# Paired-head K and Q projections with DMA spreading across partitions, and a new ScalarE order of exponentials and copies

A Trainium2 kernel in raw Bass, reviewed for correctness before it was run.

## The reference

~~~python
import numpy as np
import jax
import jax.numpy as jnp
def _softmax(x, axis=-1):
    return jax.nn.softmax(x, axis=axis)
def _gelu(x):
    return jax.nn.gelu(x, approximate=True)
def _silu(x):
    return jax.nn.silu(x)
def _sigmoid(x):
    return jax.nn.sigmoid(x)
def _layernorm(x, axis=-1, eps=1e-05):
    m = jnp.mean(x, axis=axis, keepdims=True)
    v = jnp.var(x, axis=axis, keepdims=True)
    return (x - m) / jnp.sqrt(v + eps)
def _scatter_add(tgt, idx, src, axis=0):
    return tgt.at[idx].add(src)
def _segment_sum(src, seg, n):
    return jax.ops.segment_sum(src, seg, n)
kernel_name = 'mk_adj_resnorm_d2_adj_r2_9e34f1'
def setup_inputs(seed: int=0):
    np.random.seed(seed)
    _w = jnp.asarray
    def _rec_inputs():
        import jax
        import jax.numpy as jnp
        _gk = jax.random.key(seed)
        x = -0.0005207 + 1.001 * jax.random.normal(jax.random.fold_in(_gk, 1), (4096, 256), jnp.float32)
        _w = (1.0 + jnp.arange(4096, dtype=jnp.float32)) ** (-0.5)
        _w = _w / _w.mean()
        _pij = jnp.clip(0.00195312 * _w[:, None] * _w[None, :], 0.0, 1.0)
        _a = jax.random.uniform(jax.random.fold_in(_gk, 2), (4096, 4096)) < _pij
        _af = _a.astype(jnp.float32)
        adj = _af
        return (x, adj)
    x, adj = _rec_inputs()
    def _L0_gnn_setup():
        import jax, jax.numpy as jnp
        import numpy as np
        N = 2048
        INPUT_DIM = 256
        KEY_DIM = 64
        OUT_DIM = 256
        N_HEADS = 8
        IDENTITY_BIAS = 0.01
        MASK_VAL = 1e+16
        def _xavier(key, shape, gain=np.sqrt(2.0)):
            std = gain * np.sqrt(2.0 / (shape[-2] + shape[-1]))
            return jax.random.normal(key, shape, dtype=jnp.float32) * np.float32(std)
        key = jax.random.key(seed)
        kx, ka, kk, kq, kv, ko = jax.random.split(key, 6)
        node_matrix = jax.random.normal(kx, (N, INPUT_DIM), dtype=jnp.float32)
        adjacency_matrix = jax.random.bernoulli(ka, 0.01, (N, N)).astype(jnp.float32)
        Wks = _xavier(kk, (N_HEADS, INPUT_DIM, KEY_DIM))
        Wqs = _xavier(kq, (N_HEADS, INPUT_DIM, KEY_DIM))
        Wvs = _xavier(kv, (N_HEADS, INPUT_DIM, KEY_DIM))
        Wo = _xavier(ko, (N_HEADS, KEY_DIM, OUT_DIM))
        return {'node_matrix': node_matrix, 'adjacency_matrix': adjacency_matrix, 'Wks': Wks, 'Wqs': Wqs, 'Wvs': Wvs, 'Wo': Wo}
    _L0_gnn_all = _L0_gnn_setup()
    _L0_gnn_in = {k: v for k, v in _L0_gnn_all.items() if k in ('Wks', 'Wqs', 'Wvs', 'Wo')}
    del _L0_gnn_all
    def _L1_gnn_setup():
        import jax, jax.numpy as jnp
        import numpy as np
        N = 8192
        F_IN = 256
        F_OUT = 256
        key = jax.random.key(seed)
        k = jax.random.split(key, 6)
        h = jax.random.normal(k[0], (N, F_IN), dtype=jnp.float32)
        adj = jax.random.uniform(k[1], (N, N), dtype=jnp.float32)
        W_neigh = jax.random.normal(k[2], (F_OUT, F_IN), dtype=jnp.float32) * (1.0 / np.sqrt(F_IN))
        b_neigh = jax.random.normal(k[3], (F_OUT,), dtype=jnp.float32) * 0.01
        W_self = jax.random.normal(k[4], (F_OUT, F_IN), dtype=jnp.float32) * (1.0 / np.sqrt(F_IN))
        b_self = jax.random.normal(k[5], (F_OUT,), dtype=jnp.float32) * 0.01
        return {'h': h, 'adj': adj, 'W_neigh': W_neigh, 'b_neigh': b_neigh, 'W_self': W_self, 'b_self': b_self}
    _L1_gnn_all = _L1_gnn_setup()
    _L1_gnn_in = {k: v for k, v in _L1_gnn_all.items() if k in ('W_neigh', 'b_neigh', 'W_self', 'b_self')}
    del _L1_gnn_all
    return {'x': x, 'adj': adj, 'L0_gnn_Wks': _L0_gnn_in['Wks'], 'L0_gnn_Wqs': _L0_gnn_in['Wqs'], 'L0_gnn_Wvs': _L0_gnn_in['Wvs'], 'L0_gnn_Wo': _L0_gnn_in['Wo'], 'L1_gnn_W_neigh': _L1_gnn_in['W_neigh'], 'L1_gnn_b_neigh': _L1_gnn_in['b_neigh'], 'L1_gnn_W_self': _L1_gnn_in['W_self'], 'L1_gnn_b_self': _L1_gnn_in['b_self']}
def reference(x, adj, L0_gnn_Wks, L0_gnn_Wqs, L0_gnn_Wvs, L0_gnn_Wo, L1_gnn_W_neigh, L1_gnn_b_neigh, L1_gnn_W_self, L1_gnn_b_self):
    import jax
    import jax.numpy as jnp
    def _L0_gnn_ref(node_matrix, adjacency_matrix, Wks, Wqs, Wvs, Wo):
        import jax, jax.numpy as jnp
        import numpy as np
        N = 2048
        INPUT_DIM = 256
        KEY_DIM = 64
        OUT_DIM = 256
        N_HEADS = 8
        IDENTITY_BIAS = 0.01
        MASK_VAL = 1e+16
        def _xavier(key, shape, gain=np.sqrt(2.0)):
            std = gain * np.sqrt(2.0 / (shape[-2] + shape[-1]))
            return jax.random.normal(key, shape, dtype=jnp.float32) * np.float32(std)
        n = node_matrix.shape[0]
        kd = Wks.shape[-1]
        eye = jnp.eye(n, dtype=node_matrix.dtype)
        adj = jnp.maximum(adjacency_matrix, eye)
        q = jnp.einsum('nd,hdk->hnk', node_matrix, Wqs)
        k = jnp.einsum('nd,hdk->hnk', node_matrix, Wks)
        v = jnp.einsum('nd,hdk->hnk', node_matrix, Wvs)
        scores = jnp.einsum('hqk,hmk->hqm', q, k) * kd ** (-0.5)
        scores = scores + IDENTITY_BIAS * eye - MASK_VAL * (1.0 - adj)
        att = jax.nn.softmax(scores, axis=-1)
        return jnp.einsum('hqm,hmk,hko->qo', att, v, Wo)
    def _L1_gnn_ref(h, adj, W_neigh, b_neigh, W_self, b_self):
        import jax, jax.numpy as jnp
        import numpy as np
        N = 8192
        F_IN = 256
        F_OUT = 256
        deg = jnp.sum(adj, axis=1, keepdims=True) + 1e-05
        adj_norm = adj / deg
        h_neigh = adj_norm @ h
        out = h_neigh @ W_neigh.T + b_neigh + h @ W_self.T + b_self
        return jax.nn.relu(out)
    x = _layernorm(x + _L0_gnn_ref(x, adj, L0_gnn_Wks, L0_gnn_Wqs, L0_gnn_Wvs, L0_gnn_Wo), axis=-1)
    x = _layernorm(x + _L1_gnn_ref(x, adj, L1_gnn_W_neigh, L1_gnn_b_neigh, L1_gnn_W_self, L1_gnn_b_self), axis=-1)
    return x
_drawn_inputs = setup_inputs
def setup_inputs(seed=0):
    import zlib
    import numpy as np
    out = dict(_drawn_inputs(seed))
    spreads = {}
    factors = {'L1_gnn_b_neigh': 8.0, 'L1_gnn_b_self': 8.0}
    for name, (base, spread) in spreads.items():
        noise = np.random.default_rng([zlib.crc32(name.encode()), seed]).standard_normal(out[name].shape)
        drawn = base * np.exp(spread * noise) if base else spread * noise
        out[name] = jnp.asarray(drawn.astype(out[name].dtype))
    for name, factor in factors.items():
        out[name] = (out[name] * factor).astype(out[name].dtype)
    return out
~~~

## The kernel before

This version passed the check below.

Parts that the change does not touch are left out, as marked.

~~~python
from contextlib import ExitStack
import concourse.bass as bass
from concourse import mybir
P = 128
CHUNK = 1024
SUB = 512
LN_EPS = 1e-5
DEG_EPS = 1e-5
MASK_VAL = 1e16
IDENTITY_BIAS = 0.01
LOWEST = -3.0e38
ALU = mybir.AluOpType
ACT = mybir.ActivationFunctionType
AX = mybir.AxisListType
F32 = mybir.dt.float32
F16 = mybir.dt.float16
def gnn_two_layers(nc, x, adj, Wks, Wqs, Wvs, Wo, W_neigh, b_neigh, W_self, b_self, out):
    N, D = x.shape
    H, _, KD = Wks.shape
    T = N // P
    DC = D // P
    NC = N // CHUNK
    NS = N // SUB
    BS = SUB // P
    SCALE = float(KD) ** -0.5
    HH = H // 2
    NPT = 4
    Q_HEADS = (3, 4, 7)
    assert 2 * KD == P and D == 2 * P and NC == 4 and NS == 8 and H == 8
    scratch = nc.dram_tensor("x_plus_attention", [N, D], F32, kind="Internal").ap()
    with ExitStack() as ctx:
        def sb(name, shape, dt):
            return ctx.enter_context(nc.sbuf_tensor(name, shape, dt))
        def sem(name):
            return ctx.enter_context(nc.semaphore(name))
        kstack = sb("kstack", [P, H, N], F16)
        vstack = sb("vstack", [P, H, T, P], F16)
        prob = sb("prob", [P, 2, N], F32)
        mask = sb("mask", [P, 2, N], F32)
        probT = sb("probT", [P, NPT, BS, 2, P], F16)
        q_hi = sb("q_hi", [P, H, P], F16)
        q_lo = sb("q_lo", [P, H, P], F16)
        wq = sb("wq", [P, DC, H, KD], F32)
        wreg = sb("wreg", [P, H, D], F32)
        x_tile = sb("x_tile", [P, D], F32)
        xT_tile = sb("xT_tile", [P, DC, P], F32)
        y_tile = sb("y_tile", [P, D], F32)
        head_parts = sb("head_parts", [P, 2, P], F32)
        head_out = sb("head_out", [P, P], F32)
        diag = sb("diag", [P, P], F32)
        diag_pos = sb("diag_pos", [P, P], F32)
        ident = sb("ident", [P, P], F32)
        not_ident = sb("not_ident", [P, P], F32)
        chunk_max = sb("chunk_max", [P, 2, NC], F32)
        neg_max = sb("neg_max", [P, 2], F32)
        chunk_sum = sb("chunk_sum", [P, 2, NC], F32)
        row_sum = sb("row_sum", [P, 1], F32)
        inv_sum = sb("inv_sum", [P, 1], F32)
        landing, addmask = mask[:, 0, :], mask[:, 1, :]
        x_all = prob[:, :, :].rearrange("p a n -> p (a n)").rearrange("p (t d) -> p t d", d=D)
        xT_all = mask
        wflat = wreg[:, :, :].rearrange("p h d -> p (h d)")
        wk = wflat[:, 0:DC * H * KD].rearrange("p (c h k) -> p c h k", c=DC, h=H)
        wv = wflat[:, DC * H * KD:2 * DC * H * KD].rearrange("p (c h k) -> p c h k", c=DC, h=H)
        kflat = kstack[:, :, :].rearrange("p h n -> p (h n)")
        vflat = vstack[:, :, :, :].rearrange("p h t k -> p (h t k)")
        h32 = kflat[:, 0:2 * T * D].bitcast(F32).rearrange("p (t d) -> p t d", d=D)
        self_term = kflat[:, 2 * T * D:4 * T * D].bitcast(F32).rearrange("p (t d) -> p t d", d=D)
        hsplit = vflat[:, 0:2 * T * D].rearrange("p (t s d) -> p t s d", t=T, s=2)
        adj16 = [vflat[:, 2 * T * D + i * N:2 * T * D + (i + 1) * N] for i in range(2)]
        adjT = [vflat[:, 2 * T * D + (2 + i) * N:2 * T * D + (3 + i) * N] for i in range(2)]
        pflat = prob[:, :, :].rearrange("p a n -> p (a n)")
        def carve(first, *shape):
            n = 1
# ... lines 75 to 78 left out
        w_raw = [carve(0, 2, D), carve(512, 2, D)]
        wT = [carve(1024, DC, D), carve(1536, DC, D)]
        bias_bc = [carve(2048, D), carve(2304, D)]
        bias_sum = carve(2560, D)
        hT = carve(2816, DC, P)
        stats = carve(3072, T, 6)
        mean_var = carve(3264, T, 2)
# ... lines 86 to 88 left out
        h_neigh = [carve(3904 + i * D, D) for i in range(2)]
        hnT = [carve(4416 + i * D, DC, P) for i in range(2)]
        z = [carve(4928 + i * D, D) for i in range(2)]
        o_tile = [carve(5440 + i * D, D) for i in range(2)]
# ... lines 93 to 99 left out
        deg_raw = [carve(5990 + i, 1) for i in range(2)]
        ident16 = carve(6016, P // 2).bitcast(F16)
        banks = ctx.enter_context(nc.psum_tensor("banks", [P, 8, 512], F32))
        score_ps = [banks[:, 2 * i:2 * i + 2, :] for i in range(2)]
        turn_ps = [banks[:, 4 + i, :] for i in range(3)]
        av_ps = banks[:, 7, 0:2 * P]
        def bank_of(h, use):
            before = sum(q < h for q in Q_HEADS)
            late = int(h in Q_HEADS)
            place = {"project": 4, "queries": 7}.get(use)
            if place is None:
                place = use if use < 4 else use + 1 if use < 6 else use + 1 + late
            return turn_ps[((NS + 1) * h + before + place) % 3]
        assert (H * (NS + 1) + len(Q_HEADS)) % 3 == 0
        x_loaded, wkv_loaded, wq_loaded, wo_loaded = (
            sem("x_loaded"), sem("wkv_loaded"), sem("wq_loaded"), sem("wo_loaded"))
        xtile_loaded, adj_loaded, y_stored = sem("xtile_loaded"), sem("adj_loaded"), sem("y_stored")
        const_ready, const_step = sem("const_ready"), sem("const_step")
        xT_filled, xT_emptied = sem("xT_filled"), sem("xT_emptied")
        kv_filled, kv_hi, kv_lo = sem("kv_filled"), sem("kv_hi"), sem("kv_lo")
        scores_ready, masked_ready, neg_max_ready = (
            sem("scores_ready"), sem("masked_ready"), sem("neg_max_ready"))
        exp_ready, transposed = sem("exp_ready"), sem("transposed")
        hi_ready, lo_ready, av_done = sem("hi_ready"), sem("lo_ready"), sem("av_done")
        parts_ready, head_ready, projected, y_added = (
            sem("parts_ready"), sem("head_ready"), sem("projected"), sem("y_added"))
        sum_ready, inv_ready = sem("sum_ready"), sem("inv_ready")
        xT_made, xT_ready = sem("xT_made"), sem("xT_ready")
        q_made, q_hi_ready, q_lo_ready = sem("q_made"), sem("q_hi_ready"), sem("q_lo_ready")
        pool_step, mask_ready = sem("pool_step"), sem("mask_ready")
        y_loaded, y_last_loaded, w1_loaded = sem("y_loaded"), sem("y_last_loaded"), sem("w1_loaded")
        adj1_loaded = [sem(f"adj1_loaded_{i}") for i in range(2)]
        out_stored = [sem(f"out_stored_{i}") for i in range(2)]
        stats_ready, mv_ready, std_ready, inv_std_ready, normed = (
            sem("stats_ready"), sem("mv_ready"), sem("std_ready"), sem("inv_std_ready"), sem("normed"))
        eps_ready, bias_ready, ident16_ready = sem("eps_ready"), sem("bias_ready"), sem("ident16_ready")
        h_hi_ready, h_lo_ready = sem("h_hi_ready"), sem("h_lo_ready")
        wT_made, wT_ready = sem("wT_made"), sem("wT_ready")
        hT_made, hT_ready, self_made, self_ready = (
            sem("hT_made"), sem("hT_ready"), sem("self_made"), sem("self_ready"))
        adj16_ready, adjT_made, adjT_by_act, adjT_by_dve = (
            sem("adj16_ready"), sem("adjT_made"), sem("adjT_by_act"), sem("adjT_by_dve"))
        agg_done, agg_lo_ready, deg_ready, inv_deg_ready, h_neigh_ready = (
            sem("agg_done"), sem("agg_lo_ready"), sem("deg_ready"), sem("inv_deg_ready"),
            sem("h_neigh_ready"))
        hnT_made, hnT_ready, lin_done, z_step = (
            sem("hnT_made"), sem("hnT_ready"), sem("lin_done"), sem("z_step"))
        std1_ready, out_ready = sem("std1_ready"), sem("out_ready")
        adj_rows = adj.rearrange("(t p) m -> t p m", p=P)
        x_rows = x.rearrange("(t p) d -> t p d", p=P)
# ... lines 150 to 152 left out
        def wait_apart(eng, semaphore, value):
            eng.wait_ge(semaphore, value)
            eng.nop(nofuse=True)
        @block.sync
        def _(sp):
            sp.dma_start(x_all, x.rearrange("(t p) d -> p t d", p=P)).then_inc(x_loaded, 16)
            for c in range(DC):
                sp.dma_start(wk[:, c], Wks[:, c * P:(c + 1) * P, :].rearrange("h p k -> p h k")
                             ).then_inc(wkv_loaded, 16)
                sp.dma_start(wv[:, c], Wvs[:, c * P:(c + 1) * P, :].rearrange("h p k -> p h k")
                             ).then_inc(wkv_loaded, 16)
                sp.dma_start(wq[:, c], Wqs[:, c * P:(c + 1) * P, :].rearrange("h p k -> p h k")
                             ).then_inc(wq_loaded, 16)
            sp.dma_start(x_tile[:, :], x_rows[0]).then_inc(xtile_loaded, 16)
            sp.wait_ge(kv_filled, H * NS + T)
            sp.dma_start(landing, adj_rows[0]).then_inc(adj_loaded, 16)
            for half in range(2):
                sp.dma_start(wreg[half * KD:(half + 1) * KD], Wo.rearrange("h k o -> k h o")
                             ).then_inc(wo_loaded, 16)
            def next_tile(t):
                sp.wait_ge(mask_ready, t * NC + NC)
                sp.dma_start(landing, adj_rows[t + 1]).then_inc(adj_loaded, 16)
            def store_tile(t):
                sp.wait_ge(y_added, t * H + H)
                sp.dma_start(scratch_rows[t], y_tile[:, :]).then_inc(y_stored, 16)
            def next_x(t):
                sp.wait_ge(y_added, t * H + 1)
                sp.dma_start(x_tile[:, :], x_rows[t + 1]).then_inc(xtile_loaded, 16)
            next_tile(0)
            next_x(0)
            with sp.Fori(1, T - 1) as t:
                next_tile(t)
                store_tile(t - 1)
                next_x(t)
            store_tile(T - 2)
            sp.wait_ge(transposed, (T * H - 1) * NS)
            for i, (w, b) in enumerate(((W_self, b_self), (W_neigh, b_neigh))):
                sp.dma_start(w_raw[i], w.rearrange("(c p) f -> p c f", p=P)).then_inc(w1_loaded, 16)
                sp.dma_start(bias_bc[i], b.rearrange("(a f) -> a f", a=1).broadcast_to([P, D])
                             ).then_inc(w1_loaded, 16)
            sp.wait_ge(scores_ready, T * H * NC)
            sp.wait_ge(y_stored, 16 * (T - 1))
            sp.dma_start(h32[:, 0:T - 1, :], scratch[0:(T - 1) * P, :].rearrange("(t p) d -> p t d", p=P)
                         ).then_inc(y_loaded, 16)
            sp.wait_ge(mask_ready, T * NC)
            sp.dma_start(mask[:, 0, :], adj_rows[0]).then_inc(adj1_loaded[0], 16)
            store_tile(T - 1)
# ... lines 200 to 220 left out
        def _(pool):
# ... lines 222 to 229 left out
            POOL_STEPS = NC + 5
            def prepare_mask(t, c):
                cols = slice(c * CHUNK, (c + 1) * CHUNK)
                if c == 0:
                    wait_apart(pool, adj_loaded, 16 * t + 16)
                pool.tensor_scalar(landing[:, cols], landing[:, cols], -1.0, None, ALU.add
                                   ).then_inc(pool_step, 1)
            def mask_diagonal(t):
# ... lines 238 to 252 left out
            def write_mask(t, c):
                if c == 0:
                    wait_apart(pool, pool_step, POOL_STEPS * (t + 1))
                cols = slice(c * CHUNK, (c + 1) * CHUNK)
                pool.tensor_scalar(addmask[:, cols], landing[:, cols], MASK_VAL, None, ALU.mult
                                   ).then_inc(mask_ready, 1)
            def sum_parts(g):
# ... lines 260 to 267 left out
            def tile(t, first=False, last=False):
                for h in range(H):
# ... lines 270 to 275 left out
                    if h == 6 and not last:
                        for c in range(NC):
                            wait_apart(pool, masked_ready, (t * H + H - 1) * NC + c + 1)
                            write_mask(t + 1, c)
            tile(0, first=True)
            with pool.Fori(1, T - 1) as t:
                tile(t)
            tile(T - 1, last=True)
            sum_parts(T * H - 1)
        @block.tensor
        def _(pe):
            pe.wait_ge(const_ready, 1)
            pe.wait_ge(x_loaded, 16)
            for n in range(DC * T // BS):
                if n >= 8:
                    pe.wait_ge(xT_emptied, n - 7)
                for b in range(BS):
                    blk = n * BS + b
                    mm = pe.transpose(banks[:, n % 8, b * P:(b + 1) * P],
                                      x_all[:, blk % T, (blk // T) * P:(blk // T + 1) * P], ident[:, :])
                mm.then_inc(xT_filled, 1)
            pe.wait_ge(xT_emptied, DC * T // BS)
            pe.wait_ge(wkv_loaded, 16 * 2 * DC)
            n = 0
            for h in range(H):
                for m in range(NS):
                    if n >= 8:
                        pe.wait_ge(kv_lo, n - 7)
                    for half in range(2):
                        for c in range(DC):
                            mm = pe.matmul(banks[half * KD:(half + 1) * KD, n % 8, :], wk[:, c, h, :],
                                           xT_all[:, c, m * SUB:(m + 1) * SUB],
                                           start=(c == 0), stop=(c == DC - 1))
                    mm.then_inc(kv_filled, 1)
                    n += 1
            for t in range(T):
                pe.wait_ge(kv_lo, n - 7)
                for c in range(DC):
                    mm = pe.matmul(banks[:, n % 8, :], xT_all[:, c, t * P:(t + 1) * P],
                                   wv[:, c].rearrange("p h k -> p (h k)"),
                                   start=(c == 0), stop=(c == DC - 1))
                mm.then_inc(kv_filled, 1)
                n += 1
            pe.wait_ge(kv_lo, n)
            pe.wait_ge(wq_loaded, 16 * DC)
            pe.wait_ge(wo_loaded, 32)
            def make_xT(t):
                bank = bank_of(Q_HEADS[0], "queries")
                pe.wait_ge(xtile_loaded, 16 * t + 16)
                for c in range(DC):
                    mm = pe.transpose(bank[:, c * P:(c + 1) * P], x_tile[:, c * P:(c + 1) * P], ident[:, :])
                mm.then_inc(xT_made, 1)
            def make_q(t, part):
                bank = bank_of(Q_HEADS[1 + part], "queries")
                pe.wait_ge(xT_ready, t + 1)
                for j in range(HH):
                    for c in range(DC):
                        for half in range(2):
                            mm = pe.matmul(bank[half * KD:(half + 1) * KD, j * P:(j + 1) * P],
                                           wq[:, c, part * HH + j, :], xT_tile[:, c, :],
                                           start=(c == 0), stop=(c == DC - 1), skip_group_check=True)
                mm.then_inc(q_made, 1)
            def scores(g, h, c, t):
                if c == 0 and h % HH == 0:
                    pe.wait_ge(q_lo_ready, 2 * t + h // HH + 1)
                if not (isinstance(g, int) and g == 0 and c < 2):
                    pe.wait_ge(masked_ready, g * NC + c - 1)
                for part, q in enumerate((q_hi, q_lo)):
                    for b in range(CHUNK // SUB):
                        mm = pe.matmul(score_ps[c % 2][:, b, :], q[:, h, :],
                                       kstack[:, h, c * CHUNK + b * SUB:c * CHUNK + (b + 1) * SUB],
                                       start=(part == 0), stop=(part == 1), skip_group_check=True)
                mm.then_inc(scores_ready, 1)
            def turn(g, h, s):
                if s % 2 == 0:
                    pe.wait_ge(exp_ready, g * NC + s // 2 + 1)
                bank = bank_of(h, s)
                for b in range(BS):
                    m = s * BS + b
                    mm = pe.transpose(bank[:, b * P:(b + 1) * P], prob[:, h % 2, m * P:(m + 1) * P],
                                      ident[:, :])
                mm.then_inc(transposed, 1)
            def values(g, h, s):
                pe.wait_ge(lo_ready, g * NS + s + 1)
                for b in range(BS):
                    m = s * BS + b
# ... lines 362 to 365 left out
            def project(g, h):
                pe.wait_ge(head_ready, g + 1)
                mm = pe.matmul(bank_of((h + 1) % H, "project")[:, 0:D], head_out[:, :], wreg[:, h, :],
                               start=True, stop=True)
                mm.then_inc(projected, 1)
            make_xT(0)
# ... lines 372 to 375 left out
            def tile(t, first=False, last=False):
                for h in range(H):
# ... lines 378 to 381 left out
                    ph = (h - 1) % H
                    late = h in Q_HEADS
                    if ahead:
                        scores(g + 1, nh, 0, nt)
                    if before and ph in Q_HEADS and not (last and h > 0):
                        n = Q_HEADS.index(ph)
                        if n == 0:
                            pe.wait_ge(xT_ready, t + 2)
                        else:
                            pe.wait_ge(q_lo_ready, 2 * t + 2 + n if n == 1 else 2 * t + 2)
                    turn(g, h, 0)
                    if before:
# ... lines 394 to 407 left out
                    if before:
                        project(g - 1, ph)
                    pe.wait_ge(lo_ready, g * NS + 3)
                    turn(g, h, 4)
                    values(g, h, 2)
                    pe.wait_ge(lo_ready, g * NS + 4)
                    turn(g, h, 5)
                    values(g, h, 3)
# ... lines 416 to 424 left out
                    if late:
                        pe.wait_ge(lo_ready, g * NS + 5)
                    turn(g, h, 6)
                    values(g, h, 4)
                    if late:
                        pe.wait_ge(lo_ready, g * NS + 6)
                    turn(g, h, 7)
                    values(g, h, 5)
# ... lines 433 to 463 left out
            def turn_adj(t, i, k):
                if k == 0:
                    pe.wait_ge(adj16_ready, t + 1)
                if not (isinstance(t, int) and t == 0):
                    pe.wait_ge(adjT_by_act if k % 2 == 0 else adjT_by_dve, 2 * t + k // 2 - 1)
                bank = banks[:, k, :].bitcast(F16)
                for b in range(8):
                    m = 8 * k + b
                    mm = pe.transpose(bank[:, b * P:(b + 1) * P], adj16[i][:, m * P:(m + 1) * P],
                                      ident16[:, :])
                mm.then_inc(adjT_made, 1)
            def aggregate(t, i, k):
                pe.wait_ge(adjT_by_act if k % 2 == 0 else adjT_by_dve, 2 * t + k // 2 + 1)
                for b in range(8):
                    m = 8 * k + b
                    mm = pe.matmul(banks[:, 4 + i, :], adjT[i][:, m * P:(m + 1) * P],
                                   hsplit[:, m].rearrange("p s d -> p (s d)"),
                                   start=(m == 0), stop=(m == T - 1))
                if k == 3:
                    mm.then_inc(agg_done, 1)
            def turn_neigh(t, i):
                pe.wait_ge(h_neigh_ready, t + 1)
                for c in range(DC):
                    mm = pe.transpose(banks[:, 6, c * P:(c + 1) * P], h_neigh[i][:, c * P:(c + 1) * P],
                                      ident[:, :])
                mm.then_inc(hnT_made, 1)
            def linear(t, i):
                pe.wait_ge(hnT_ready, t + 1)
                for c in range(DC):
                    mm = pe.matmul(banks[:, 7, 0:D], hnT[i][:, c, :], wT[1][:, c, :],
                                   start=(c == 0), stop=(c == DC - 1))
                mm.then_inc(lin_done, 1)
            pe.wait_ge(self_ready, T)
# ... lines 497 to 500 left out
            def pair(t2, first=False, last=False):
                for i in range(2):
# ... lines 503 to 505 left out
                    for k in range(4):
# ... lines 507 to 513 left out
                        if k == 2 and before:
                            linear(t - 1, 1 - i)
            pair(0, first=True)
            with pe.Fori(1, T // 2 - 1) as t2:
                pair(t2)
            pair(T // 2 - 1, last=True)
            turn_neigh(T - 1, 1)
            linear(T - 1, 1)
        @block.scalar
        def _(act):
            for n in range(DC * T // BS):
                act.wait_ge(xT_filled, n + 1)
                blk = n * BS
                act.activation(xT_all[:, blk // T, (blk % T) * P:(blk % T + BS) * P], banks[:, n % 8, :],
                               ACT.Copy).then_inc(xT_emptied, 1)
            n = 0
            for h in range(H):
                for m in range(NS):
                    act.wait_ge(kv_filled, n + 1)
                    act.activation(kstack[:, h, m * SUB:(m + 1) * SUB], banks[:, n % 8, :], ACT.Copy
                                   ).then_inc(kv_hi, 1)
                    n += 1
            for t in range(T):
                act.wait_ge(kv_filled, n + 1)
                act.activation(vstack[:, :, t, 0:KD], banks[:, n % 8, :].rearrange("p (h k) -> p h k", h=H),
                               ACT.Copy).then_inc(kv_hi, 1)
                n += 1
            def copy_xT(t):
                act.wait_ge(xT_made, t + 1)
                act.activation(xT_tile[:, :, :].rearrange("p c q -> p (c q)"),
                               bank_of(Q_HEADS[0], "queries")[:, 0:D], ACT.Copy).then_inc(xT_ready, 1)
            def high_q(t, part):
                act.wait_ge(q_made, 2 * t + part + 1)
                act.activation(q_hi[:, part * HH:(part + 1) * HH, :].rearrange("p h q -> p (h q)"),
                               bank_of(Q_HEADS[1 + part], "queries"), ACT.Copy, scale=SCALE
                               ).then_inc(q_hi_ready, 1)
            def exps(g, h, c):
                if c == 0:
                    act.wait_ge(neg_max_ready, g + 1)
                cols = prob[:, h % 2, c * CHUNK:(c + 1) * CHUNK]
                act.activation(cols, cols, ACT.Exp, bias=neg_max[:, h % 2:h % 2 + 1],
                               accum_out=chunk_sum[:, h % 2, c:c + 1]).then_inc(exp_ready, 1)
            def high(g, h, s):
                act.wait_ge(transposed, g * NS + s + 1)
                act.activation(probT[:, s % NPT, :, 0, :], bank_of(h, s).rearrange("p (b q) -> p b q", b=BS),
                               ACT.Copy).then_inc(hi_ready, 1)
            def take_parts(g):
                act.wait_ge(av_done, g * NS + NS)
                act.activation(head_parts[:, :, :].rearrange("p s q -> p (s q)"), av_ps, ACT.Copy
                               ).then_inc(parts_ready, 1)
            copy_xT(0)
            high_q(0, 0)
            high_q(0, 1)
            exps(0, 0, 0)
            def tile(t, first=False, last=False):
                for h in range(H):
                    g = t * H + h
                    exps(g, h, 1)
                    high(g, h, 0)
                    high(g, h, 1)
                    if not (first and h == 0):
                        take_parts(g - 1)
                    exps(g, h, 2)
                    high(g, h, 2)
                    high(g, h, 3)
                    exps(g, h, 3)
                    high(g, h, 4)
                    high(g, h, 5)
                    if h in Q_HEADS and not last:
                        if h == Q_HEADS[0]:
                            copy_xT(t + 1)
                        else:
                            high_q(t + 1, Q_HEADS.index(h) - 1)
                    high(g, h, 6)
                    high(g, h, 7)
                    if not (last and h == H - 1):
                        exps(g + 1, h + 1, 0)
            tile(0, first=True)
            with act.Fori(1, T - 1) as t:
                tile(t)
            tile(T - 1, last=True)
            take_parts(T * H - 1)
            for i in range(2):
                act.wait_ge(wT_made, i + 1)
                act.activation(wT[i].rearrange("p c o -> p (c o)"), banks[:, i, :], ACT.Copy
                               ).then_inc(wT_ready, 1)
            act.wait_ge(eps_ready, 1)
            act.wait_ge(mv_ready, T)
            act.activation(std_all, mean_var[:, :, 1], ACT.Sqrt, bias=eps_col).then_inc(std_ready, 1)
            for t in range(T):
                act.wait_ge(normed, t + 1)
                act.activation(hsplit[:, t, 0, :], h32[:, t, :], ACT.Copy).then_inc(h_hi_ready, 1)
                act.wait_ge(hT_made, t + 1)
                if t >= 1:
                    act.wait_ge(self_made, t)
                act.activation(hT.rearrange("p c q -> p (c q)"), banks[:, 2, 0:D], ACT.Copy
                               ).then_inc(hT_ready, 1)
            def convert(t, i, t2):
                act.wait_ge(adj1_loaded[i], 16 * t2 + 16)
                if not (isinstance(t, int) and t < 2):
                    act.wait_ge(adjT_made, 4 * t - 4)
                    act.wait_ge(inv_deg_ready, 2 * t - 2)
                act.activation(adj16[i], mask[:, i, :], ACT.Copy, accum_out=deg_raw[i]
                               ).then_inc(adj16_ready, 1)
            def empty_adj(t, i, k):
                act.wait_ge(adjT_made, 4 * t + k + 1)
                if not (isinstance(t, int) and t < 2):
                    act.wait_ge(agg_done, t - 1)
                act.activation(adjT[i][:, 8 * k * P:8 * (k + 1) * P], banks[:, k, :].bitcast(F16), ACT.Copy
                               ).then_inc(adjT_by_act, 1)
            def scale_low(t, i):
                act.wait_ge(agg_done, t + 1)
                act.wait_ge(inv_deg_ready, 2 * t + 2)
                act.activation(agg_lo[i], banks[:, 4 + i, D:2 * D], ACT.Copy, scale=inv_deg[i]
                               ).then_inc(agg_lo_ready, 1)
            def copy_neigh(t, i):
                act.wait_ge(hnT_made, t + 1)
                act.activation(hnT[i].rearrange("p c q -> p (c q)"), banks[:, 6, 0:D], ACT.Copy
                               ).then_inc(hnT_ready, 1)
            def deviation(t, i):
# ... lines 634 to 639 left out
            def pair(t2, first=False, last=False):
                for i in range(2):
# ... lines 642 to 654 left out
                    if before:
                        deviation(t - 1, 1 - i)
            pair(0, first=True)
            with act.Fori(1, T // 2 - 1) as t2:
                pair(t2)
            pair(T // 2 - 1, last=True)
            scale_low(T - 1, 1)
            copy_neigh(T - 1, 1)
            deviation(T - 1, 1)
        @block.vector
        def _(dve):
            n = 0
            for h in range(H):
                for m in range(NS):
                    dve.wait_ge(kv_hi, n + 1)
                    low = kstack[KD:P, h, m * SUB:(m + 1) * SUB]
                    dve.tensor_tensor(low, banks[KD:P, n % 8, :], low, ALU.subtract).then_inc(kv_lo, 1)
                    n += 1
            for t in range(T):
                dve.wait_ge(kv_hi, n + 1)
                dve.tensor_tensor(vstack[:, :, t, KD:P], banks[:, n % 8, :].rearrange("p (h k) -> p h k", h=H),
                                  vstack[:, :, t, 0:KD], ALU.subtract).then_inc(kv_lo, 1)
                n += 1
            def low_q(t, part):
                dve.wait_ge(q_hi_ready, 2 * t + part + 1)
                heads = slice(part * HH, (part + 1) * HH)
                dve.scalar_tensor_tensor(out=q_lo[:, heads, :].rearrange("p h q -> p (h q)"),
                                         in0=bank_of(Q_HEADS[1 + part], "queries"), scalar=SCALE,
                                         in1=q_hi[:, heads, :].rearrange("p h q -> p (h q)"),
                                         op0=ALU.mult, op1=ALU.subtract).then_inc(q_lo_ready, 1)
            def add_mask(g, h, c, t):
                if h == 0:
                    wait_apart(dve, mask_ready, t * NC + c + 1)
                wait_apart(dve, scores_ready, g * NC + c + 1)
                cols = slice(c * CHUNK, (c + 1) * CHUNK)
                dve.tensor_tensor_reduce(prob[:, h % 2, cols],
                                         score_ps[c % 2].rearrange("p b n -> p (b n)"), addmask[:, cols],
                                         1.0, LOWEST, ALU.add, ALU.max,
                                         chunk_max[:, h % 2, c:c + 1]).then_inc(masked_ready, 1)
            def max_of_row(g, h):
                dve.wait_ge(masked_ready, g * NC + NC)
                dve.tensor_reduce(neg_max[:, h % 2:h % 2 + 1], chunk_max[:, h % 2, :], AX.X, ALU.max,
                                  negate=True).then_inc(neg_max_ready, 1)
            def low(g, h, s):
                dve.wait_ge(hi_ready, g * NS + s + 1)
                dve.tensor_tensor(probT[:, s % NPT, :, 1, :], bank_of(h, s).rearrange("p (b q) -> p b q", b=BS),
                                  probT[:, s % NPT, :, 0, :], ALU.subtract).then_inc(lo_ready, 1)
            def sum_row(g, h):
                dve.wait_ge(exp_ready, g * NC + NC)
# ... lines 704 to 707 left out
            def add_head(g, h, t):
# ... lines 709 to 712 left out
                else:
                    dve.wait_ge(xtile_loaded, 16 * t + 16)
                    if not (isinstance(t, int) and t == 0):
                        dve.wait_ge(y_stored, 16 * t)
                dve.scalar_tensor_tensor(out=y_tile[:, :], in0=bank_of((h + 1) % H, "project")[:, 0:D],
                                         scalar=inv_sum[:, 0:1],
                                         in1=x_tile[:, :] if h == 0 else y_tile[:, :],
# ... lines 720 to 725 left out
            def tile(t, first=False, last=False):
                for h in range(H):
# ... lines 728 to 730 left out
                    if ahead:
                        add_mask(g + 1, nh, 0, nt)
                    low(g, h, 0)
                    low(g, h, 1)
                    if ahead:
                        add_mask(g + 1, nh, 1, nt)
                    low(g, h, 2)
                    low(g, h, 3)
                    if ahead:
                        add_mask(g + 1, nh, 2, nt)
                    if not (first and h == 0):
                        add_head(g - 1, (h - 1) % H, t)
                    sum_row(g, h)
                    low(g, h, 4)
                    invert_sum(g)
                    low(g, h, 5)
                    if ahead:
                        add_mask(g + 1, nh, 3, nt)
                        max_of_row(g + 1, nh)
                    if h in Q_HEADS[1:] and not last:
                        low_q(t + 1, Q_HEADS.index(h) - 1)
                    low(g, h, 6)
# ... lines 753 to 776 left out
            AHEAD = 2
            for t in range(T + AHEAD):
                if t < T:
                    dve.tensor_scalar(h32[:, t, :], h32[:, t, :], mean_var[:, t, 0:1],
                                      inv_std_all[:, t:t + 1], ALU.subtract, ALU.mult).then_inc(normed, 1)
                if t >= AHEAD:
                    u = t - AHEAD
# ... lines 784 to 806 left out
            def add_and_relu(t, i):
                dve.wait_ge(lin_done, t + 1)
                dve.tensor_tensor(z[i], banks[:, 7, 0:D], self_term[:, t, :], ALU.add).then_inc(z_step, 1)
                dve.wait_ge(z_step, 4 * t + 1)
                dve.scalar_tensor_tensor(out=z[i], in0=z[i], scalar=0.0, in1=h32[:, t, :],
# ... lines 812 to 816 left out
            def normalise(t, i, stored):
# ... lines 818 to 822 left out
                dve.tensor_scalar(o_tile[i], z[i], mean_var1[i][:, 0:1], inv_std1[i],
                                  ALU.subtract, ALU.mult).then_inc(out_ready, 1)
            degree(0, 0)
            empty_adj(0, 0, 1)
# ... lines 827 to 847 left out
_INS = ['x', 'adj', 'L0_gnn_Wks', 'L0_gnn_Wqs', 'L0_gnn_Wvs', 'L0_gnn_Wo',
        'L1_gnn_W_neigh', 'L1_gnn_b_neigh', 'L1_gnn_W_self', 'L1_gnn_b_self']
_OUTS = [((4096, 256), 'float32')]
def kernel(**inputs):
# ... lines 852 to 857 left out
    for name in _INS:
        a = _np.ascontiguousarray(inputs[name])
        arrays[f"in_{name}_dram"] = a
        args.append(nc.dram_tensor(f"in_{name}_dram", a.shape, _mybir.dt.from_np(a.dtype), kind="ExternalInput").ap())
    for i, (shape, dtype) in enumerate(_OUTS):
        dt = _mybir.dt.from_np(_np.dtype(dtype))
        args.append(nc.dram_tensor(f"out_{i}_dram", shape, dt, kind="ExternalOutput").ap())
# ... lines 865 to 869 left out
~~~

## The change

The K and Q projections are made to fill all 128 output columns with two heads at once, where each head was previously computed twice to fill both partition halves. The high and low float16 parts are formed once for the pair. DMAs issued from SP then place each head where the score matmuls expect it: K high over K low in `kstack`, and the same Q on both halves of `q_hi` and `q_lo`. ScalarE also interleaves its exponentials differently with the copies of transposed probabilities, so that the first copy of a head starts sooner.

~~~diff
--- before.py
+++ after.py
@@ -57,8 +57,10 @@
         row_sum = sb("row_sum", [P, 1], F32)
         inv_sum = sb("inv_sum", [P, 1], F32)
         landing, addmask = mask[:, 0, :], mask[:, 1, :]
         x_all = prob[:, :, :].rearrange("p a n -> p (a n)").rearrange("p (t d) -> p t d", d=D)
+        k_pair = prob[:, :, :].rearrange("p a n -> p (a n)").bitcast(F16).rearrange(
+            "p (i s n) -> p i s n", i=2, s=2)
         xT_all = mask
         wflat = wreg[:, :, :].rearrange("p h d -> p (h d)")
         wk = wflat[:, 0:DC * H * KD].rearrange("p (c h k) -> p c h k", c=DC, h=H)
         wv = wflat[:, DC * H * KD:2 * DC * H * KD].rearrange("p (c h k) -> p c h k", c=DC, h=H)
@@ -116,8 +118,10 @@
         xtile_loaded, adj_loaded, y_stored = sem("xtile_loaded"), sem("adj_loaded"), sem("y_stored")
         const_ready, const_step = sem("const_ready"), sem("const_step")
         xT_filled, xT_emptied = sem("xT_filled"), sem("xT_emptied")
         kv_filled, kv_hi, kv_lo = sem("kv_filled"), sem("kv_hi"), sem("kv_lo")
+        k_spread = [sem(f"k_spread_{i}") for i in range(2)]
+        q_spread = [sem(f"q_spread_{i}") for i in range(2)]
         scores_ready, masked_ready, neg_max_ready = (
             sem("scores_ready"), sem("masked_ready"), sem("neg_max_ready"))
         exp_ready, transposed = sem("exp_ready"), sem("transposed")
         hi_ready, lo_ready, av_done = sem("hi_ready"), sem("lo_ready"), sem("av_done")
@@ -163,13 +167,32 @@
                              ).then_inc(wkv_loaded, 16)
                 sp.dma_start(wq[:, c], Wqs[:, c * P:(c + 1) * P, :].rearrange("h p k -> p h k")
                              ).then_inc(wq_loaded, 16)
             sp.dma_start(x_tile[:, :], x_rows[0]).then_inc(xtile_loaded, 16)
-            sp.wait_ge(kv_filled, H * NS + T)
+            for j in range(H // 2):
+                for s, ready in enumerate((kv_hi, kv_lo)):
+                    sp.wait_ge(ready, (j + 1) * NS)
+                    for e in range(2):
+                        sp.dma_start(kstack[s * KD:(s + 1) * KD, 2 * j + e, :],
+                                     k_pair[e * KD:(e + 1) * KD, j % 2, s, :]).then_inc(k_spread[j % 2], 16)
+            sp.wait_ge(kv_filled, H // 2 * NS + T)
             sp.dma_start(landing, adj_rows[0]).then_inc(adj_loaded, 16)
             for half in range(2):
                 sp.dma_start(wreg[half * KD:(half + 1) * KD], Wo.rearrange("h k o -> k h o")
                              ).then_inc(wo_loaded, 16)
+            def spread_q(t, part):
+                sp.wait_ge(q_lo_ready, 2 * t + part + 1)
+                even = slice(part * HH, (part + 1) * HH, 2)
+                odd = slice(part * HH + 1, (part + 1) * HH, 2)
+                for q in (q_hi, q_lo):
+                    for half in range(2):
+                        sp.dma_start(q[half * KD:(half + 1) * KD, odd, :], q[KD:P, even, :]
+                                     ).then_inc(q_spread[part], 16)
+                sp.wait_ge(q_spread[part], 96 * t + 64)
+                for q in (q_hi, q_lo):
+                    sp.dma_start(q[KD:P, even, :], q[0:KD, even, :]).then_inc(q_spread[part], 16)
+            for part in range(2):
+                spread_q(0, part)
             def next_tile(t):
                 sp.wait_ge(mask_ready, t * NC + NC)
                 sp.dma_start(landing, adj_rows[t + 1]).then_inc(adj_loaded, 16)
             def store_tile(t):
@@ -177,14 +200,19 @@
                 sp.dma_start(scratch_rows[t], y_tile[:, :]).then_inc(y_stored, 16)
             def next_x(t):
                 sp.wait_ge(y_added, t * H + 1)
                 sp.dma_start(x_tile[:, :], x_rows[t + 1]).then_inc(xtile_loaded, 16)
+            def next_q(t):
+                for part in range(2):
+                    spread_q(t + 1, part)
             next_tile(0)
             next_x(0)
+            next_q(0)
             with sp.Fori(1, T - 1) as t:
                 next_tile(t)
                 store_tile(t - 1)
                 next_x(t)
+                next_q(t)
             store_tile(T - 2)
             sp.wait_ge(transposed, (T * H - 1) * NS)
             for i, (w, b) in enumerate(((W_self, b_self), (W_neigh, b_neigh))):
                 sp.dma_start(w_raw[i], w.rearrange("(c p) f -> p c f", p=P)).then_inc(w1_loaded, 16)
@@ -296,17 +324,17 @@
                 mm.then_inc(xT_filled, 1)
             pe.wait_ge(xT_emptied, DC * T // BS)
             pe.wait_ge(wkv_loaded, 16 * 2 * DC)
             n = 0
-            for h in range(H):
+            for j in range(H // 2):
                 for m in range(NS):
                     if n >= 8:
                         pe.wait_ge(kv_lo, n - 7)
-                    for half in range(2):
-                        for c in range(DC):
-                            mm = pe.matmul(banks[half * KD:(half + 1) * KD, n % 8, :], wk[:, c, h, :],
-                                           xT_all[:, c, m * SUB:(m + 1) * SUB],
-                                           start=(c == 0), stop=(c == DC - 1))
+                    for c in range(DC):
+                        mm = pe.matmul(banks[:, n % 8, :],
+                                       wk[:, c, 2 * j:2 * j + 2, :].rearrange("p h k -> p (h k)"),
+                                       xT_all[:, c, m * SUB:(m + 1) * SUB],
+                                       start=(c == 0), stop=(c == DC - 1))
                     mm.then_inc(kv_filled, 1)
                     n += 1
             for t in range(T):
                 pe.wait_ge(kv_lo, n - 7)
@@ -316,8 +344,10 @@
                                    start=(c == 0), stop=(c == DC - 1))
                 mm.then_inc(kv_filled, 1)
                 n += 1
             pe.wait_ge(kv_lo, n)
+            for i in range(2):
+                pe.wait_ge(k_spread[i], 64 * (H // 4))
             pe.wait_ge(wq_loaded, 16 * DC)
             pe.wait_ge(wo_loaded, 32)
             def make_xT(t):
                 bank = bank_of(Q_HEADS[0], "queries")
@@ -327,18 +357,19 @@
                 mm.then_inc(xT_made, 1)
             def make_q(t, part):
                 bank = bank_of(Q_HEADS[1 + part], "queries")
                 pe.wait_ge(xT_ready, t + 1)
-                for j in range(HH):
+                for j in range(HH // 2):
+                    h = part * HH + 2 * j
                     for c in range(DC):
-                        for half in range(2):
-                            mm = pe.matmul(bank[half * KD:(half + 1) * KD, j * P:(j + 1) * P],
-                                           wq[:, c, part * HH + j, :], xT_tile[:, c, :],
-                                           start=(c == 0), stop=(c == DC - 1), skip_group_check=True)
+                        mm = pe.matmul(bank[:, j * P:(j + 1) * P],
+                                       wq[:, c, h:h + 2, :].rearrange("p h k -> p (h k)"),
+                                       xT_tile[:, c, :], start=(c == 0), stop=(c == DC - 1),
+                                       skip_group_check=True)
                 mm.then_inc(q_made, 1)
             def scores(g, h, c, t):
                 if c == 0 and h % HH == 0:
-                    pe.wait_ge(q_lo_ready, 2 * t + h // HH + 1)
+                    pe.wait_ge(q_spread[h // HH], 96 * (t + 1))
                 if not (isinstance(g, int) and g == 0 and c < 2):
                     pe.wait_ge(masked_ready, g * NC + c - 1)
                 for part, q in enumerate((q_hi, q_lo)):
                     for b in range(CHUNK // SUB):
@@ -526,12 +557,14 @@
                 blk = n * BS
                 act.activation(xT_all[:, blk // T, (blk % T) * P:(blk % T + BS) * P], banks[:, n % 8, :],
                                ACT.Copy).then_inc(xT_emptied, 1)
             n = 0
-            for h in range(H):
+            for j in range(H // 2):
                 for m in range(NS):
                     act.wait_ge(kv_filled, n + 1)
-                    act.activation(kstack[:, h, m * SUB:(m + 1) * SUB], banks[:, n % 8, :], ACT.Copy
+                    if m == 0 and j >= 2:
+                        act.wait_ge(k_spread[j % 2], 64 * (j // 2))
+                    act.activation(k_pair[:, j % 2, 0, m * SUB:(m + 1) * SUB], banks[:, n % 8, :], ACT.Copy
                                    ).then_inc(kv_hi, 1)
                     n += 1
             for t in range(T):
                 act.wait_ge(kv_filled, n + 1)
@@ -543,11 +576,11 @@
                 act.activation(xT_tile[:, :, :].rearrange("p c q -> p (c q)"),
                                bank_of(Q_HEADS[0], "queries")[:, 0:D], ACT.Copy).then_inc(xT_ready, 1)
             def high_q(t, part):
                 act.wait_ge(q_made, 2 * t + part + 1)
-                act.activation(q_hi[:, part * HH:(part + 1) * HH, :].rearrange("p h q -> p (h q)"),
-                               bank_of(Q_HEADS[1 + part], "queries"), ACT.Copy, scale=SCALE
-                               ).then_inc(q_hi_ready, 1)
+                act.activation(q_hi[:, part * HH:(part + 1) * HH:2, :],
+                               bank_of(Q_HEADS[1 + part], "queries")[:, 0:2 * P].rearrange(
+                                   "p (j q) -> p j q", j=2), ACT.Copy, scale=SCALE).then_inc(q_hi_ready, 1)
             def exps(g, h, c):
                 if c == 0:
                     act.wait_ge(neg_max_ready, g + 1)
                 cols = prob[:, h % 2, c * CHUNK:(c + 1) * CHUNK]
@@ -567,15 +600,15 @@
             exps(0, 0, 0)
             def tile(t, first=False, last=False):
                 for h in range(H):
                     g = t * H + h
+                    high(g, h, 0)
                     exps(g, h, 1)
-                    high(g, h, 0)
                     high(g, h, 1)
                     if not (first and h == 0):
                         take_parts(g - 1)
+                    high(g, h, 2)
                     exps(g, h, 2)
-                    high(g, h, 2)
                     high(g, h, 3)
                     exps(g, h, 3)
                     high(g, h, 4)
                     high(g, h, 5)
@@ -584,11 +617,11 @@
                             copy_xT(t + 1)
                         else:
                             high_q(t + 1, Q_HEADS.index(h) - 1)
                     high(g, h, 6)
-                    high(g, h, 7)
                     if not (last and h == H - 1):
                         exps(g + 1, h + 1, 0)
+                    high(g, h, 7)
             tile(0, first=True)
             with act.Fori(1, T - 1) as t:
                 tile(t)
             tile(T - 1, last=True)
@@ -663,25 +696,26 @@
             deviation(T - 1, 1)
         @block.vector
         def _(dve):
             n = 0
-            for h in range(H):
+            for j in range(H // 2):
                 for m in range(NS):
                     dve.wait_ge(kv_hi, n + 1)
-                    low = kstack[KD:P, h, m * SUB:(m + 1) * SUB]
-                    dve.tensor_tensor(low, banks[KD:P, n % 8, :], low, ALU.subtract).then_inc(kv_lo, 1)
+                    cols = slice(m * SUB, (m + 1) * SUB)
+                    dve.tensor_tensor(k_pair[:, j % 2, 1, cols], banks[:, n % 8, :], k_pair[:, j % 2, 0, cols],
+                                      ALU.subtract).then_inc(kv_lo, 1)
                     n += 1
             for t in range(T):
                 dve.wait_ge(kv_hi, n + 1)
                 dve.tensor_tensor(vstack[:, :, t, KD:P], banks[:, n % 8, :].rearrange("p (h k) -> p h k", h=H),
                                   vstack[:, :, t, 0:KD], ALU.subtract).then_inc(kv_lo, 1)
                 n += 1
             def low_q(t, part):
                 dve.wait_ge(q_hi_ready, 2 * t + part + 1)
-                heads = slice(part * HH, (part + 1) * HH)
-                dve.scalar_tensor_tensor(out=q_lo[:, heads, :].rearrange("p h q -> p (h q)"),
-                                         in0=bank_of(Q_HEADS[1 + part], "queries"), scalar=SCALE,
-                                         in1=q_hi[:, heads, :].rearrange("p h q -> p (h q)"),
+                even = slice(part * HH, (part + 1) * HH, 2)
+                dve.scalar_tensor_tensor(out=q_lo[:, even, :],
+                                         in0=bank_of(Q_HEADS[1 + part], "queries")[:, 0:2 * P].rearrange(
+                                             "p (j q) -> p j q", j=2), scalar=SCALE, in1=q_hi[:, even, :],
                                          op0=ALU.mult, op1=ALU.subtract).then_inc(q_lo_ready, 1)
             def add_mask(g, h, c, t):
                 if h == 0:
                     wait_apart(dve, mask_ready, t * NC + c + 1)
~~~

## The check

The check is the build for the chip, then a run in the instruction-level simulator with its race detector on. The run must end, and the outputs must be finite and agree with the reference within bounds. The ways it can end:

A. it passes
B. a data race: two accesses to the same memory (SBUF, PSUM or DRAM) that nothing orders, a PSUM bank conflict among them
C. a semaphore race: a wait that different increments can meet, or an increment or clear that is not ordered with a wait and can change what the wait sees
D. deadlock or hang: instructions wait on each other for ever, whether the build finds the cycle, the simulator stops, or the run times out
E. NaN or inf turns up in an output or on the way
F. wrong values: finite, but they differ from the reference by more than the check allows
G. a read of memory that was never written or still holds another tile's data, or an access out of bounds
H. the build refuses the kernel: no space, an operand or instruction that the hardware rules do not allow, or a check of the builder such as low-precision accumulation
I. the chip stops the program with an error

## The review, before the run

**K staging, `k_pair` (aliases `prob`).** ScalarE writes the high part and VectorE the low part. SP reads each after `sp.wait_ge(ready, (j + 1) * NS)`.
- Four DMAs per `j` add 64 to `k_spread[j % 2]`. Each semaphore serves two values of `j`, so it ends at 128, and PE waits for `64 * (H // 4)` = 128.
- Slot reuse at j = 2 and 3 is guarded by `act.wait_ge(k_spread[j % 2], 64 * (j // 2))`, which is 64. The next DMAs on that semaphore need a later `kv_hi`, so no other increment can meet the wait.
- VectorE's rewrite of the low part is ordered through `kv_hi`.
- The earlier tenant `x_all` is finished, because PE waits for every `xT_emptied` first. The later tenant, scores in `prob`, comes after PE's `k_spread` waits.

**Counts.** `kv_filled`, `kv_hi` and `kv_lo` now end at 4·8 + 32 = 64. SP's wait `H // 2 * NS + T` is 64, and PE's `n` is also 64. Landing and Wo therefore still overwrite `xT_all` and the K/V weights only after the last projection.

**K layout.** Head 2j+e sits on rows 64e to 64e+63 of the pair. It is copied to rows 0–63 (s = 0, high) and 64–127 (s = 1, low). All of `kstack` is written.

**Q spreading, the place that deserves the least trust.** After `high_q` and `low_q`, the even slot holds head h on the low partitions and head h+1 on the high ones.
- Four DMAs copy the high half into both halves of the odd slot. Their reads and writes touch different head slots, so they are disjoint.
- Only after `q_spread >= 96 * t + 64` do two more DMAs overwrite the high half of the even slot. At that wait the full issued total is exactly 96t + 64, so a partial sum cannot satisfy it.
- PE waits for `96 * (t + 1)`, again the full total. The next tile's DMAs need `q_lo_ready`, which PE makes possible only after passing that wait.
- Overwrite against readers: `make_q(t+1, 0)` runs at h = 4, when the scores of heads 0–3 are done. `make_q(t+1, 1)` runs at h = 7, when those of heads 4–7 are done. `q_made` carries this through ScalarE and VectorE to SP.
- Coverage: `spread_q(0)` runs at the start, `next_q(0)` covers tile 1, and the loop covers tiles 2 to T−1.

**SP in-order blocking.** In trip t, `spread_q(t+1, 0)` follows `next_x(t)`, which needs the head-0 add done at h = 1. Its data exists at h = 4 and PE needs it at h = 7. Part 1 is made at h = 7 and needed at h = 3 of the next tile. The delayed `next_tile` and `store_tile` need only events from the end of tile t or the start of tile t+1. No cycle appears.

**ScalarE order.**
- `high(0)` needs only chunk 0's exponential, already issued.
- `high(2)` needs chunk 1, issued just before. `take_parts(g-1)` still precedes it, so `av_ps` can be released.
- `exps(g+1, 0)` before `high(7)` needs `max_of_row(g+1)`, which VectorE issues before `low(6)`. Nothing there depends on `high(7)`.
- Each `high` still waits on `transposed`, so `probT` slots and turn banks keep their protection.

**PSUM.** `make_q` finishes each column group before the next `start`. The K banks are reused after `kv_lo`, which follows both readers. `q_lo_ready` still guards reuse of the query bank.

**Build.** The stepped slices `1:4:2` and `5:8:2` must give two entries each to match the even slices. The operands have two free dims and start at partition 0, or at 0/64 for the DMAs. No SBUF is added and only four semaphores are.

**Numerics.** The high/low products are the same as before. SBUF-to-SBUF copies preserve the bits.

A 0.88, B 0.03, C 0.02, D 0.03, E 0.003, F 0.01, G 0.007, H 0.017, I 0.003

Forecast: A

## The result

The version passed the check.

## Which parts matter

Each of these was run through the same check:

- the change without its part at lines 172 to 187 (from `def next_tile(t):`) of the kernel before: deadlocked ("DeadlockException: Deadlock detected! / simulate(): machine quiescent with 53 timeline(s) still parked — deadlock: /   core 0 I-246: parked on SemWait { wait: SyncWait { sync_type: semaphore, id: 126, ant_name: Some("parts_ready"), wait_mode: sem_ge_imm, wait_value: Some(1), wait_reg: None }, receive_overhead_ns: 35 }")
- the change without its part at lines 331 to 533 (from `for j in range(HH):`) of the kernel before: produced NaN or inf ("NonfiniteError: prob has 1014 nan elements, 1.5472412109375%")

## Why

**The K staging through `prob`.** ScalarE now writes the high part to `k_pair[:, j % 2, 0, m * SUB:(m + 1) * SUB]`. VectorE waits for `kv_hi`, reads that high part and writes the low part to `k_pair[:, j % 2, 1, cols]`. SP copies either part only after `sp.wait_ge(ready, (j + 1) * NS)`.

The second run without a part decides that the two engines must agree on the place. Its lines 331 to 533 cover the new `make_q`, the wait in `scores`, and ScalarE's K loop. With them left out, ScalarE writes `kstack` again while VectorE still reads `k_pair`.

`prob` then still holds `x_all` in float32, read as float16. The message fits this: 1014 at 1.547% means 65536 elements, which is one 128 × 512 operand of the K subtraction. About one in 64 is also what random low halves of float32 words would give, because an all-ones exponent has a chance of 1/32 and only half the slots are low halves. That link is deduced from the numbers. The run says nothing about the other two pieces it removed.

**Reuse of the K slots.** At j = 2 and 3 ScalarE waits on `act.wait_ge(k_spread[j % 2], 64 * (j // 2))`, which is 64. That is the whole of the four DMAs issued on the semaphore so far. The Trainium skill's DMA page warns that a wait can be met early when two DMAs in flight share a semaphore. One semaphore per slot avoids this; with a single one, j = 1's increments could fill j = 0's count (not run).

**The Q spread.** Nothing but `spread_q` increments `q_spread`. PE starts heads 0 and 4 of each tile with `pe.wait_ge(q_spread[h // HH], 96 * (t + 1))`.

The first run without a part removes `spread_q` and all its calls. In ScalarE's order, `exps(0, 0, 0)` comes before the first `take_parts`, which is the only kind of call that increments `parts_ready`. That exponential waits for `neg_max_ready`, hence for masked scores, hence for PE's first scores, and PE's wait for 96 is never met. A wait for `parts_ready` to reach 1 stays parked, as the message shows. PE's own parked wait is not printed; it is deduced.

That value of 1 also says the stop came before the first head's parts were taken, so the initial `spread_q(0, part)` calls were among what was missing.

**Overwriting the even slots.** Four DMAs read `q[KD:P, even, :]`, and two later ones write it. `sp.wait_ge(q_spread[part], 96 * t + 64)` stands between them, with 64 the full count issued in that round. By the same page, nothing orders DMAs across the 16 engines; with this wait the reads are finished before the writes start. The current tile's Q operands are safe from the next tile's writes too: the next tile's `q_made` follows PE's last scores for the same half, and carries the order through ScalarE and VectorE to SP.

**The ScalarE order.** `high(g, h, 2)` needs turns that wait on chunk 1's exponential, and `exps(g, h, 1)` still precedes it. Placing `high(g, h, 2)` ahead of that exponential would leave PE waiting for `exp_ready` and ScalarE for `transposed` (not run). `exps(g + 1, h + 1, 0)` now precedes `high(g, h, 7)`, and VectorE issues `max_of_row(g + 1, nh)` before `low(g, h, 6)`, so nothing there waits for `high` 7.

**Not settled.** No run removes the reordering, the `k_spread` waits or the middle Q wait alone. The pass shows that the whole holds, not that each of these is needed.

## On a chip

The simulator pass does not show the speed on a chip: each Q half now takes two dependent rounds of SBUF-to-SBUF DMAs on SP's in-order stream, and the skill's DMA page puts a fixed cost of about 2 µs on a DMA. For correctness, the code waits for full semaphore totals, which that page calls the point where all data has landed. No chip run is shown.

## The review in hindsight

The forecast of A was right. The deciding step was the count work on `q_spread`: "At that wait the full issued total is exactly 96t + 64, so a partial sum cannot satisfy it", together with PE's 96(t + 1) and the list of which call covers which tile. The first run without a part confirms that PE depends on that chain. The K paragraph named ScalarE's high part and VectorE's low part, ordered through `kv_hi`, but not VectorE's read of the high part from `k_pair`; the second run shows what happens when that read and ScalarE's write part.

There is one small gap. The ScalarE paragraph traced waits for the earlier `exps(g + 1, h + 1, 0)` but not its write to `chunk_sum`, whose slot `sum_row` of head g−1 read before. VectorE issues that `sum_row` ahead of the `max_of_row` that releases the exponential, which orders them; the review did not say so.

## What to carry to other kernels

When a producer moves to a staging buffer, check for each reader that it reads the place now written, or a copy of it that the reader waits for, and ask what the buffer held before: an old tenant read in another dtype can turn up as NaN, as the second run without a part suggests. When a consumer's wait moves to a new semaphore, list every increment, the prologue's included, since without them the first consumer parks and other engines can follow. For several DMAs on one semaphore, the skill's DMA page supports waiting only for the full total issued, with separate semaphores for slots that are in flight together.
